# A change to a kernel

A Trainium2 kernel in raw Bass. Each change is traced through the code before it is run; then its result is given, and at the end why.

## The inputs

From the reference program:

~~~python
kernel_name = 'mk_seq_preln_d1_jaxref_r4_b50cec'
_drawn_inputs = setup_inputs
def setup_inputs(seed: int=0):
    np.random.seed(seed)
    _w = jnp.asarray
    def _L0_attn_setup():
        import jax, jax.numpy as jnp
        import numpy as np
        DIM = 256
        H = 16
        DH = DIM // H
        def _l2norm(a):
            n = jnp.linalg.norm(a, axis=-1, keepdims=True)
            return a / jnp.maximum(n, 1e-12)
        key = jax.random.key(seed)
        ks = jax.random.split(key, 6)
        B, T = (4, 1024)
        s = 0.02
        return {'x': jax.random.normal(ks[0], (B, T, DIM), jnp.float32), 'Wqkv': jax.random.normal(ks[1], (3 * DIM, DIM), jnp.float32) * s, 'Wg': jax.random.normal(ks[2], (H, DIM), jnp.float32) * s, 'bg': jnp.zeros((H,), jnp.float32), 'Wb': jax.random.normal(ks[3], (H, DIM), jnp.float32) * s, 'bb': jnp.zeros((H,), jnp.float32), 'Wout': jax.random.normal(ks[4], (DIM, DIM), jnp.float32) * s}
    _L0_attn_in = _L0_attn_setup()
    def _L0_ffn_setup():
        import jax, jax.numpy as jnp
        import numpy as np
        BLOCK = 16
        _GRID = jnp.array([0.0, 0.5, 1.0, 1.5, 2.0, 3.0, 4.0, 6.0], dtype=jnp.float32)
        _MID = jnp.array([0.25, 0.75, 1.25, 1.75, 2.5, 3.5, 5.0], dtype=jnp.float32)
        def fp4_quant_dequant(x):
            shape = x.shape
            xb = x.reshape(shape[:-1] + (shape[-1] // BLOCK, BLOCK))
            scale = jnp.max(jnp.abs(xb), axis=-1, keepdims=True) / 6.0
            scale = jnp.maximum(scale, jnp.float32(1e-12))
            xn = xb / scale
            idx = jnp.searchsorted(_MID, jnp.abs(xn))
            q = _GRID[idx] * jnp.sign(xn) * scale
            return q.reshape(shape)
        def fp4_linear(x, w):
            xq = fp4_quant_dequant(x)
            wq = fp4_quant_dequant(w)
            return jnp.einsum('bsk,nk->bsn', xq, wq)
        key = jax.random.key(seed)
        k1, k2, k3, k4 = jax.random.split(key, 4)
        H, I = (256, 704)
        x = jax.random.normal(k1, (4, 1024, H), dtype=jnp.float32)
        w_gate = jax.random.normal(k2, (I, H), dtype=jnp.float32) * 0.02
        w_up = jax.random.normal(k3, (I, H), dtype=jnp.float32) * 0.02
        w_down = jax.random.normal(k4, (H, I), dtype=jnp.float32) * 0.02
        return {'x': x, 'w_gate': w_gate, 'w_up': w_up, 'w_down': w_down}
    _L0_ffn_in = _L0_ffn_setup()
    _d = {'L0_attn_x': _L0_attn_in['x'], 'L0_attn_Wqkv': _L0_attn_in['Wqkv'], 'L0_attn_Wg': _L0_attn_in['Wg'], 'L0_attn_bg': _L0_attn_in['bg'], 'L0_attn_Wb': _L0_attn_in['Wb'], 'L0_attn_bb': _L0_attn_in['bb'], 'L0_attn_Wout': _L0_attn_in['Wout'], 'L0_ffn_w_gate': _L0_ffn_in['w_gate'], 'L0_ffn_w_up': _L0_ffn_in['w_up'], 'L0_ffn_w_down': _L0_ffn_in['w_down']}
    _x0 = _d['L0_attn_x']
    _d['L0_attn_x'] = jax.random.normal(jax.random.fold_in(jax.random.key(seed), 1), (8, 1024, 256), dtype=_x0.dtype)
    del _x0
    return _d
def setup_inputs(seed=0):
    import zlib
    import numpy as np
    out = dict(_drawn_inputs(seed))
    spreads = {'L0_attn_bg': (0.0, 0.8), 'L0_attn_bb': (0.0, 0.8)}
    factors = {'L0_attn_Wqkv': 3.701, 'L0_attn_Wg': 8.0, 'L0_attn_Wb': 8.0, 'L0_attn_Wout': 3.663}
    for name, (base, spread) in spreads.items():
        noise = np.random.default_rng([zlib.crc32(name.encode()), seed]).standard_normal(out[name].shape)
        drawn = base * np.exp(spread * noise) if base else spread * noise
        out[name] = jnp.asarray(drawn.astype(out[name].dtype))
    for name, factor in factors.items():
        out[name] = (out[name] * factor).astype(out[name].dtype)
    return out
~~~

## The kernel

This version passes the check below.

~~~python
from contextlib import ExitStack
import concourse.bass as bass
from concourse import mybir
F32 = mybir.dt.float32
I32 = mybir.dt.int32
ALU = mybir.AluOpType
ACT = mybir.ActivationFunctionType
AX_X = mybir.AxisListType.X
P = 128
FP4_BLOCK = 16
LN_EPS = 1e-5
NORM_FLOOR = 1e-24
MAGIC = float(2 ** 22)
MAG_BASE = 1.25
MAG_SLOPE = 0.16
RSQRT_BITS = 1597463007.0
NEWTON_STEPS = 3
TIE_DOWN = 1.0 - 2.0 ** -22
class Done:
    def __init__(self, eng, sem):
        self.eng, self.sem, self.n = eng, sem, 0
    def mark(self, ins):
        ins.then_inc(self.sem, 1)
        self.n += 1
        return self.n
    def wait(self, count):
        self.eng.wait_ge(self.sem, count)
    def step(self, ins):
        self.wait(self.mark(ins))
    def restart(self):
        self.wait(self.n)
        self.eng.sem_clear(self.sem)
def wait_past(eng, sem, count):
    if not isinstance(count, int) or count > 0:
        eng.wait_ge(sem, count)
def build(nc, x, w_proj, gate_bias, w_out, w_gu, w_down, out):
    NT, _, D = x.shape
    NPROJ = w_proj.shape[1]
    NG = gate_bias.shape[1]
    H = NG // 2
    DH = D // H
    B = P // H
    STEPS = P // B
    F2 = w_gu.shape[0]
    F = F2 // 2
    KC = D // P
    FULL = F // P
    FC = FULL + 1
    FR = F - FULL * P
    PIECE = F // 2
    GU_TILES = F2 // P
    assert D == KC * P and F2 % P == 0 and NPROJ == 3 * D + NG and PIECE <= 512 and NT % 2 == 0
    NF = 4 * DH + 1
    KA, Q, KB, V, AL = 0, DH, 2 * DH, 3 * DH, 4 * DH
    NB_X, NB_H = D // FP4_BLOCK, F // FP4_BLOCK
    feat_dram = nc.dram_tensor("feat_dram", [NT, P, H * NF], F32, kind="Internal").ap()
    o_dram = nc.dram_tensor("o_dram", [NT, P, H * DH], F32, kind="Internal").ap()
    with ExitStack() as ctx:
        def sb(name, shape):
            return ctx.enter_context(nc.sbuf_tensor(name, shape, F32))
        def sem(name):
            return ctx.enter_context(nc.semaphore(name))
        ident = sb("ident", [P, P])
        ones_row = sb("ones_row", [1, P])
        minus_half = sb("minus_half", [P, 2 * H])
        ln_eps = sb("ln_eps", [P, 1])
        inv_d = sb("inv_d", [P, 1])
        bias = sb("bias", [1, NG])
        wprojT = sb("wprojT", [P, KC, NPROJ])
        woutT = sb("woutT", [P, KC, D])
        wguT = sb("wguT", [P, KC, F2])
        wdT = sb("wdT", [P, FC, D])
        w_rows = sb("w_rows", [P, GU_TILES * D + KC * F])
        w_gu_rows = w_rows[:, 0:GU_TILES * D]
        w_down_rows = w_rows[:, GU_TILES * D:GU_TILES * D + KC * F]
        xa = sb("xa", [P, D])
        junk = sb("junk", [P, D])
        ln_a = sb("ln_a", [P, 6])
        xn_a = sb("xn_a", [P, D])
        xnT = sb("xnT", [P, KC, P])
        sq = sb("sq", [P, 2 * D])
        gates = sb("gates", [P, NG])
        minus_a = sb("minus_a", [P, H])
        ss = sb("ss", [P, 2 * H])
        rn = sb("rn", [P, 2 * H])
        newton = sb("newton", [P, 2 * H])
        rna = sb("rna", [P, H])
        rnb = sb("rnb", [P, H])
        feat = sb("feat", [P, H, NF])
        lane = sb("lane", [P, 2, STEPS, NF])
        S = sb("S", [P, 2, DH, DH])
        kprod = sb("kprod", [P, 2, STEPS, DH, DH + 1])
        qprod = sb("qprod", [P, 2, DH, DH])
        outer = sb("outer", [P, DH, DH])
        u = sb("u", [P, DH])
        o_lane = sb("o_lane", [P, 2, STEPS, DH])
        xc = sb("xc", [P, D])
        o_tok = sb("o_tok", [P, D])
        oT = sb("oT", [P, KC, P])
        x2 = sb("x2", [P, 2, D])
        ln_c = sb("ln_c", [P, 6])
        xn_c = sb("xn_c", [P, D])
        xq = sb("xq", [P, D])
        xqT = sb("xqT", [P, KC, P])
        gate = sb("gate", [P, F])
        hid = sb("hid", [P, F])
        hqT = sb("hqT", [P, FC, P])
        outb = sb("outb", [P, D])
        def quant_buffers(name, n):
            k = n // FP4_BLOCK
            return {"amax": sb(name + "_amax", [P, k]), "scale": sb(name + "_scale", [P, k]),
                    "inv": sb(name + "_inv", [P, k]), "r": sb(name + "_r", [P, n]), "m": sb(name + "_m", [P, n])}
        qx = quant_buffers("qx", D)
        qh = quant_buffers("qh", F)
        qw_gu = quant_buffers("qw_gu", GU_TILES * D)
        qw_down = quant_buffers("qw_down", KC * F)
        ps_qk, ps_vg, ps_tr, ps_g0, ps_g1, ps_u0, ps_u1, ps_y = (
            ctx.enter_context(nc.psum_tensor(n, [P, 512], F32))
            for n in ("ps_qk", "ps_vg", "ps_tr", "ps_g0", "ps_g1", "ps_u0", "ps_u1", "ps_y"))
        w_loaded = sem("w_loaded")
        wproj_loaded = sem("wproj_loaded")
        w_gu_loaded = sem("w_gu_loaded")
        w_down_loaded = sem("w_down_loaded")
        consts_ready = sem("consts_ready")
        w_scaled = sem("w_scaled")
        w_mag = sem("w_mag")
        w_quantised = sem("w_quantised")
        w_turned = sem("w_turned")
        w_kept = sem("w_kept")
        dve_done = (sem("dve_done_even"), sem("dve_done_odd"))
        act_done = sem("act_done")
        pool_done = sem("pool_done")
        xa_loaded = sem("xa_loaded")
        var_a = sem("var_a")
        rstd_a = sem("rstd_a")
        xn_a_ready = sem("xn_a_ready")
        xn_a_turned = sem("xn_a_turned")
        xnT_ready = sem("xnT_ready")
        projected = sem("projected")
        squared = sem("squared")
        gates_ready = sem("gates_ready")
        norms_ready = sem("norms_ready")
        scales_ready = sem("scales_ready")
        feat_ready = sem("feat_ready")
        feat_stored = sem("feat_stored")
        lane_loaded = sem("lane_loaded")
        v_placed = sem("v_placed")
        state_ready = sem("state_ready")
        recurred = sem("recurred")
        o_stored = sem("o_stored")
        o_loaded = sem("o_loaded")
        xc_loaded = sem("xc_loaded")
        o_turned = sem("o_turned")
        oT_ready = sem("oT_ready")
        y_ready = sem("y_ready")
        x2_ready = sem("x2_ready")
        rstd_c = sem("rstd_c")
        xn_c_ready = sem("xn_c_ready")
        x_scaled = sem("x_scaled")
        x_mag = sem("x_mag")
        xq_ready = sem("xq_ready")
        xq_turned = sem("xq_turned")
        xqT_ready = sem("xqT_ready")
        gu_ready = sem("gu_ready")
        silu_ready = sem("silu_ready")
        h_scaled = sem("h_scaled")
        h_mag = sem("h_mag")
        hq_ready = sem("hq_ready")
        hq_turned = sem("hq_turned")
        hqT_ready = sem("hqT_ready")
        down_ready = sem("down_ready")
        out_ready = sem("out_ready")
        out_stored = sem("out_stored")
        FFN_BANKS = (ps_g0, ps_g1, ps_u0, ps_u1)
        GU_GROUPS = [(c, j, min(4, GU_TILES - j)) for c in range(KC) for j in range(0, GU_TILES, 4)]
        block = ctx.enter_context(nc.Block())
        def over(ap, n):
            return ap.unsqueeze(2).broadcast_to([P, ap.shape[1], n])
        def blocks(ap):
            return ap.rearrange("p (k e) -> p k e", e=FP4_BLOCK)
        def turns(eng, turn, weights=None):
            turn(-1, 1)
            turn(0, 0)
            if weights:
                weights()
            turn(1, 1)
            with eng.Fori(1, NT // 2 - 1) as pair:
                turn(2 * pair, 0)
                turn(2 * pair + 1, 1)
            for n in range(NT - 2, NT + 2):
                turn(n, n & 1)
        def first(n):
            return isinstance(n, int) and n == -1
        def has(n, shift):
            return not isinstance(n, int) or 0 <= n + shift < NT
        @block.sync
        def _(sp):
            sp.dma_start(xa[:], x[0]).then_inc(xa_loaded, 16)
            sp.dma_start(wprojT[:], w_proj.rearrange("(c p) n -> p c n", p=P)).then_inc(wproj_loaded, 16)
            sp.dma_start(bias[:], gate_bias).then_inc(wproj_loaded, 16)
            sp.dma_start(w_gu_rows.rearrange("p (j k) -> p j k", k=D),
                         w_gu.rearrange("(j p) k -> p j k", p=P)).then_inc(w_gu_loaded, 16)
            sp.dma_start(w_down_rows.rearrange("p (j k) -> p j k", k=F),
                         w_down.rearrange("(j p) k -> p j k", p=P)).then_inc(w_down_loaded, 16)
            sp.dma_start(woutT[:], w_out.rearrange("(c p) n -> p c n", p=P)).then_inc(w_loaded, 16)
            def at(dram, n):
                return dram[n] if isinstance(n, int) else dram[bass.ds(n, 1)].rearrange("n p d -> (n p) d")
            def turn(n, parity):
                if has(n, -1):
                    sp.wait_ge(recurred, n)
                    sp.dma_start(at(o_dram, n - 1).rearrange("(t b) (h i) -> (b h) t i", b=B, h=H),
                                 o_lane[:, 1 - parity]).then_inc(o_stored, 16)
                    sp.wait_ge(o_stored, 16 * n)
                    wait_past(sp, o_turned, n - 1)
                    sp.dma_start(o_tok[:], at(o_dram, n - 1)).then_inc(o_loaded, 16)
                    wait_past(sp, y_ready, n - 1)
                    sp.dma_start(xc[:], at(x, n - 1)).then_inc(xc_loaded, 16)
                if has(n, 1):
                    sp.wait_ge(gates_ready, n + 2)
                    sp.wait_ge(feat_ready, n + 2)
                    sp.dma_start(at(feat_dram, n + 1), feat[:].rearrange("p h f -> p (h f)")).then_inc(feat_stored, 16)
                    sp.wait_ge(feat_stored, 16 * (n + 2))
                    sp.dma_start(lane[:, 1 - parity],
                                 at(feat_dram, n + 1).rearrange("(t b) (h f) -> (b h) t f", b=B, h=H)
                                 ).then_inc(lane_loaded, 16)
                if has(n, 2) and has(n, 1):
                    sp.wait_ge(xn_a_ready, n + 2)
                    sp.dma_start(xa[:], at(x, n + 2)).then_inc(xa_loaded, 16)
                if has(n, -2):
                    sp.wait_ge(out_ready, n - 1)
                    sp.dma_start(at(out, n - 2), outb[:]).then_inc(out_stored, 16)
            turns(sp, turn)
            sp.wait_ge(out_stored, 16 * NT)
        @block.gpsimd
        def _(pool):
            own = Done(pool, pool_done)
            own.mark(nc.gpsimd.memset(ident[:], 0.0))
            nc.gpsimd.memset(minus_half[:], -0.5).then_inc(consts_ready, 1)
            nc.gpsimd.memset(ln_eps[:], LN_EPS).then_inc(consts_ready, 1)
            nc.gpsimd.memset(inv_d[:], 1.0 / D).then_inc(consts_ready, 1)
            nc.gpsimd.memset(ones_row[:], 1.0).then_inc(consts_ready, 1)
            own.restart()
            own.n = 0
            nc.gpsimd.affine_select(out=ident[:], in_=ident[:], compare_op=ALU.not_equal, fill=1.0, base=0,
                                    pattern=[[-1, P]], channel_multiplier=1).then_inc(consts_ready, 1)
            pool.wait_ge(consts_ready, 5)
            def layer_norm_scale(own, ln, done):
                own.step(nc.gpsimd.tensor_tensor(ln[:, 2:3], ln[:, 1:2], inv_d[:], ALU.mult))
                own.step(nc.gpsimd.tensor_tensor(ln[:, 3:4], ln[:, 2:3], ln_eps[:], ALU.add))
                own.step(nc.gpsimd.tensor_tensor(ln[:, 4:5], ln[:, 3:4], minus_half[:, 0:1], ALU.pow))
                nc.gpsimd.tensor_tensor(ln[:, 5:6], ln[:, 0:1], ln[:, 4:5], ALU.mult).then_inc(done, 1)
            def turn(n, parity):
                own = Done(pool, pool_done)
                if has(n, 1):
                    pool.wait_ge(var_a, n + 2)
                    layer_norm_scale(own, ln_a, rstd_a)
                if has(n, -1):
                    pool.wait_ge(x2_ready, n)
                    layer_norm_scale(own, ln_c, rstd_c)
                if has(n, 1):
                    pool.wait_ge(norms_ready, n + 2)
                    for _ in range(NEWTON_STEPS):
                        own.step(nc.gpsimd.tensor_tensor(newton[:], ss[:], rn[:], ALU.mult))
                        own.step(nc.gpsimd.tensor_tensor(newton[:], newton[:], rn[:], ALU.mult))
                        own.step(nc.gpsimd.tensor_scalar(newton[:], newton[:], -0.5, 1.5, ALU.mult, ALU.add))
                        own.step(nc.gpsimd.tensor_tensor(rn[:], newton[:], rn[:], ALU.mult))
                    pool.wait_ge(gates_ready, n + 2)
                    nc.gpsimd.tensor_tensor(rna[:], rn[:, H:2 * H], minus_a[:], ALU.mult).then_inc(scales_ready, 1)
                    nc.gpsimd.tensor_tensor(rnb[:], rn[:, H:2 * H], gates[:, H:NG], ALU.mult).then_inc(scales_ready, 1)
                if own.n:
                    own.restart()
            turns(pool, turn)
        @block.scalar
        def _(act):
            def magnitude(q, n, scaled, mag, count):
                act.wait_ge(scaled, count)
                nc.scalar.activation(q["m"][:, 0:n], q["r"][:, 0:n], ACT.Square,
                                     scale=(MAG_SLOPE * MAGIC) ** 0.5).then_inc(mag, 1)
            def turned_wide(dst, banks):
                nc.scalar.copy(dst[:, 0:4, :], banks[0][:].rearrange("p (c n) -> p c n", n=P))
                nc.scalar.copy(dst[:, 4:5, :], banks[1][:, 0:P].rearrange("p (c n) -> p c n", n=P))
                return nc.scalar.copy(dst[0:FR, 5:6, :], banks[1][0:FR, P:2 * P].rearrange("p (c n) -> p c n", n=P))
            def weights():
                for g, (c, j, m) in enumerate(GU_GROUPS):
                    act.wait_ge(w_turned, g + 1)
                    nc.scalar.copy(wguT[:, c, j * P:(j + m) * P], FFN_BANKS[g % 4][:, 0:m * P]).then_inc(w_kept, 1)
                for j in range(KC):
                    g = len(GU_GROUPS) + j
                    act.wait_ge(w_turned, g + 1)
                    turned_wide(wdT[:, :, j * P:(j + 1) * P], FFN_BANKS[2 * j:2 * j + 2]).then_inc(w_kept, 1)
            def spread(own, src, ln, done):
                own.step(nc.scalar.activation(junk[:], src, ACT.Identity, accum_out=ln[:, 2:3]))
                own.step(nc.scalar.activation(ln[:, 0:1], ln[:, 2:3], ACT.Copy, scale=-1.0 / D))
                nc.scalar.activation(junk[:], src, ACT.Square, bias=ln[:, 0:1], accum_out=ln[:, 1:2]).then_inc(done, 1)
            def flat(ap):
                return ap.rearrange("p c n -> p (c n)")
            def turn(n, parity):
                own = Done(act, act_done)
                if has(n, 1):
                    act.wait_ge(xa_loaded, 16 * (n + 2))
                    spread(own, xa[:], ln_a, var_a)
                    act.wait_ge(rstd_a, n + 2)
                    nc.scalar.activation(xn_a[:], xa[:], ACT.Identity, scale=ln_a[:, 4:5],
                                         bias=ln_a[:, 5:6]).then_inc(xn_a_ready, 1)
                    act.wait_ge(xn_a_turned, n + 2)
                    nc.scalar.copy(flat(xnT[:]), ps_tr[:, 0:KC * P]).then_inc(xnT_ready, 1)
                if has(n, -2):
                    magnitude(qh, F, h_scaled, h_mag, n - 1)
                if has(n, 1):
                    act.wait_ge(projected, n + 2)
                    nc.scalar.activation(sq[:], ps_qk[:], ACT.Square).then_inc(squared, 1)
                    wait_past(act, feat_stored, 16 * (n + 1))
                    nc.scalar.copy(feat[:, :, V:V + DH], ps_vg[:, 0:D].rearrange("p (h j) -> p h j", h=H))
                    own.step(nc.scalar.activation(gates[:], ps_vg[:, D:D + NG], ACT.Sigmoid))
                    nc.scalar.activation(minus_a[:], gates[:, 0:H], ACT.Copy, scale=-1.0)
                    nc.scalar.copy(feat[:, :, AL:AL + 1], gates[:, 0:H].unsqueeze(2)).then_inc(gates_ready, 1)
                if has(n, -1):
                    act.wait_ge(o_turned, n)
                    nc.scalar.copy(flat(oT[:]), ps_tr[:, 0:KC * P]).then_inc(oT_ready, 1)
                    act.wait_ge(y_ready, n)
                    own.step(nc.scalar.copy(x2[:, 1 - parity], ps_tr[:, KC * P:KC * P + D]))
                    spread(own, x2[:, 1 - parity], ln_c, x2_ready)
                    act.wait_ge(rstd_c, n)
                    nc.scalar.activation(xn_c[:], x2[:, 1 - parity], ACT.Identity, scale=ln_c[:, 4:5],
                                         bias=ln_c[:, 5:6]).then_inc(xn_c_ready, 1)
                if has(n, -2):
                    act.wait_ge(hq_turned, n - 1)
                    turned_wide(hqT[:], FFN_BANKS).then_inc(hqT_ready, 1)
                    act.wait_ge(down_ready, n - 1)
                    wait_past(act, out_stored, 16 * (n - 2))
                    nc.scalar.copy(outb[:], ps_y[:, 0:D]).then_inc(out_ready, 1)
                if has(n, -1):
                    magnitude(qx, D, x_scaled, x_mag, n)
                    act.wait_ge(xq_turned, n)
                    nc.scalar.copy(flat(xqT[:]), ps_tr[:, 0:KC * P]).then_inc(xqT_ready, 1)
                if first(n):
                    magnitude(qw_gu, GU_TILES * D, w_scaled, w_mag, 1)
                    magnitude(qw_down, KC * F, w_scaled, w_mag, 2)
                if has(n, 1):
                    act.wait_ge(lane_loaded, 16 * (n + 2))
                    wait_past(act, recurred, n)
                    nc.scalar.copy(kprod[:, 1 - parity, :, :, DH], lane[:, 1 - parity, :, V:V + DH]).then_inc(v_placed, 1)
                if has(n, -1):
                    act.wait_ge(gu_ready, n)
                    nc.scalar.activation(gate[:, 0:PIECE], ps_g0[:, 0:PIECE], ACT.Silu)
                    nc.scalar.activation(gate[:, PIECE:F], ps_g1[:, 0:PIECE], ACT.Silu).then_inc(silu_ready, 1)
                if own.n:
                    own.restart()
            turns(act, turn, weights)
        @block.tensor
        def _(pe):
            def transposed(src):
                for c in range(KC):
                    last = nc.tensor.transpose(ps_tr[:, c * P:(c + 1) * P], src[:, c * P:(c + 1) * P], ident[:])
                return last
            def transposed_wide(src, banks):
                for c in range(FC):
                    w = P if c < FULL else FR
                    bank = banks[c // 4]
                    last = nc.tensor.transpose(bank[0:w, (c % 4) * P:(c % 4 + 1) * P], src[:, c * P:c * P + w], ident[:])
                return last
            pe.wait_ge(consts_ready, 5)
            pe.wait_ge(wproj_loaded, 32)
            def weights():
                pe.wait_ge(w_quantised, 1)
                for g, (c, j0, m) in enumerate(GU_GROUPS):
                    wait_past(pe, w_kept, g - 3)
                    for j in range(j0, j0 + m):
                        last = nc.tensor.transpose(FFN_BANKS[g % 4][:, (j - j0) * P:(j - j0 + 1) * P],
                                                   w_gu_rows[:, j * D + c * P:j * D + (c + 1) * P], ident[:])
                    last.then_inc(w_turned, 1)
                pe.wait_ge(w_quantised, 2)
                pe.wait_ge(w_kept, len(GU_GROUPS))
                for j in range(KC):
                    transposed_wide(w_down_rows[:, j * F:(j + 1) * F], FFN_BANKS[2 * j:2 * j + 2]).then_inc(w_turned, 1)
                pe.wait_ge(w_kept, len(GU_GROUPS) + KC)
                pe.wait_ge(w_loaded, 16)
            def turn(n, parity):
                if has(n, 1):
                    pe.wait_ge(xn_a_ready, n + 2)
                    wait_past(pe, xqT_ready, n - 1)
                    transposed(xn_a).then_inc(xn_a_turned, 1)
                    pe.wait_ge(xnT_ready, n + 2)
                    wait_past(pe, feat_ready, n + 1)
                    for c in range(KC):
                        nc.tensor.matmul(ps_qk[:], xnT[:, c, :], wprojT[:, c, 0:2 * D], start=(c == 0),
                                         stop=(c == KC - 1))
                    wait_past(pe, gates_ready, n + 1)
                    for c in range(KC):
                        nc.tensor.matmul(ps_vg[:, 0:D + NG], xnT[:, c, :], wprojT[:, c, 2 * D:NPROJ],
                                         start=(c == 0), stop=False)
                    nc.tensor.matmul(ps_vg[:, D:D + NG], ones_row[:], bias[:], start=False,
                                     stop=True).then_inc(projected, 1)
                if has(n, -1):
                    pe.wait_ge(o_loaded, 16 * n)
                    if has(n, 1):
                        pe.wait_ge(xnT_ready, n + 2)
                    transposed(o_tok).then_inc(o_turned, 1)
                    pe.wait_ge(xc_loaded, 16 * n)
                    pe.wait_ge(oT_ready, n)
                    y = ps_tr[:, KC * P:KC * P + D]
                    nc.tensor.matmul(y, ident[:], xc[:], start=True, stop=False)
                    for c in range(KC):
                        last = nc.tensor.matmul(y, oT[:, c, :], woutT[:, c, :], start=False, stop=(c == KC - 1))
                    last.then_inc(y_ready, 1)
                if has(n, -2):
                    pe.wait_ge(hq_ready, n - 1)
                    transposed_wide(hid, FFN_BANKS).then_inc(hq_turned, 1)
                    wait_past(pe, out_ready, n - 2)
                    pe.wait_ge(hqT_ready, n - 1)
                    nc.tensor.matmul(ps_y[:, 0:D], ident[:], x2[:, parity], start=True, stop=False)
                    for c in range(FC):
                        w = P if c < FULL else FR
                        last = nc.tensor.matmul(ps_y[:, 0:D], hqT[0:w, c, :], wdT[0:w, c, :], start=False,
                                                stop=(c == FC - 1))
                    last.then_inc(down_ready, 1)
                if has(n, -1):
                    pe.wait_ge(xq_ready, n)
                    transposed(xq).then_inc(xq_turned, 1)
                    pe.wait_ge(xqT_ready, n)
                    for i, bank in enumerate(FFN_BANKS):
                        for c in range(KC):
                            last = nc.tensor.matmul(bank[:, 0:PIECE], xqT[:, c, :],
                                                    wguT[:, c, i * PIECE:(i + 1) * PIECE], start=(c == 0),
                                                    stop=(c == KC - 1))
                    last.then_inc(gu_ready, 1)
            turns(pe, turn, weights)
        @block.vector
        def _(dve):
            def block_max(q, src, n):
                return nc.vector.tensor_reduce(q["amax"][:, 0:n // FP4_BLOCK], blocks(src), AX_X, ALU.max,
                                               apply_absolute_value=True)
            def block_scale(q, n):
                k = n // FP4_BLOCK
                return nc.vector.tensor_scalar(q["scale"][:, 0:k], q["amax"][:, 0:k], 1.0 / 6.0, 1e-12,
                                               ALU.mult, ALU.max)
            def block_inverse(q, n):
                k = n // FP4_BLOCK
                return nc.vector.reciprocal(q["inv"][:, 0:k], q["scale"][:, 0:k])
            def to_grid(q, src, n):
                return nc.vector.scalar_tensor_tensor(blocks(q["r"][:, 0:n]), blocks(src), TIE_DOWN,
                                                      over(q["inv"][:, 0:n // FP4_BLOCK], FP4_BLOCK),
                                                      ALU.mult, ALU.mult)
            def add_magic(q, n):
                return nc.vector.scalar_tensor_tensor(q["r"][:, 0:n], q["m"][:, 0:n], MAG_BASE * MAGIC,
                                                      q["r"][:, 0:n], ALU.add, ALU.add)
            def take_magic(q, n):
                return nc.vector.scalar_tensor_tensor(q["r"][:, 0:n], q["m"][:, 0:n], MAG_BASE * MAGIC,
                                                      q["r"][:, 0:n], ALU.add, ALU.subtract, reverse1=True)
            def from_grid(q, dst, n):
                return nc.vector.tensor_tensor(blocks(dst), blocks(q["r"][:, 0:n]),
                                               over(q["scale"][:, 0:n // FP4_BLOCK], FP4_BLOCK), ALU.mult)
            own = Done(dve, dve_done[0])
            own.mark(nc.vector.memset(S[:, 0], 0.0))
            own.restart()
            def turn(n, parity):
                own = Done(dve, dve_done[parity])
                ended = {}
                def keep(name, ins):
                    ended[name] = own.mark(ins)
                def w_max(q, rows, n, loaded):
                    dve.wait_ge(loaded, 16)
                    keep("w_max", block_max(q, rows, n))
                def w_grid(q, rows, n):
                    own.wait(ended["w_max"])
                    own.step(block_scale(q, n))
                    own.step(block_inverse(q, n))
                    to_grid(q, rows, n).then_inc(w_scaled, 1)
                def w_add(q, n, count):
                    dve.wait_ge(w_mag, count)
                    keep("w_add", add_magic(q, n))
                def w_take(q, n):
                    own.wait(ended["w_add"])
                    keep("w_take", take_magic(q, n))
                def w_out(q, rows, n):
                    if "w_take" in ended:
                        own.wait(ended["w_take"])
                    from_grid(q, rows, n).then_inc(w_quantised, 1)
                def hidden(i):
                    if i == 0:
                        dve.wait_ge(silu_ready, n - 1)
                    part = slice(i * PIECE, (i + 1) * PIECE)
                    keep("hidden", nc.vector.tensor_tensor(hid[:, part], (ps_u0, ps_u1)[i][:, 0:PIECE],
                                                           gate[:, part], ALU.mult))
                def h_max():
                    own.wait(ended["hidden"])
                    keep("h_max", block_max(qh, hid[:], F))
                def h_scale():
                    own.wait(ended["h_max"])
                    keep("h_scale", block_scale(qh, F))
                def h_inverse():
                    own.wait(ended["h_scale"])
                    keep("h_inverse", block_inverse(qh, F))
                def h_grid():
                    own.wait(ended["h_inverse"])
                    to_grid(qh, hid[:], F).then_inc(h_scaled, 1)
                def h_add():
                    dve.wait_ge(h_mag, n - 1)
                    keep("h_add", add_magic(qh, F))
                def h_take():
                    own.wait(ended["h_add"])
                    keep("h_take", take_magic(qh, F))
                def h_out():
                    own.wait(ended["h_take"])
                    from_grid(qh, hid[:], F).then_inc(hq_ready, 1)
                def norm_sums():
                    dve.wait_ge(squared, n + 2)
                    wait_past(dve, scales_ready, 2 * (n + 1))
                    keep("norm_sums", nc.vector.tensor_reduce(ss[:], sq[:].rearrange("p (k j) -> p k j", j=DH),
                                                              AX_X, ALU.add))
                def norm_floor():
                    own.wait(ended["norm_sums"])
                    keep("norm_floor", nc.vector.tensor_scalar(ss[:], ss[:], NORM_FLOOR, None, ALU.max))
                def norm_guess():
                    own.wait(ended["norm_floor"])
                    nc.vector.tensor_scalar(rn[:].bitcast(I32), ss[:].bitcast(I32), -0.5, RSQRT_BITS, ALU.mult,
                                            ALU.add).then_inc(norms_ready, 1)
                def feature(at, cols, scales, last=False):
                    if at == Q:
                        dve.wait_ge(scales_ready, 2 * (n + 2))
                    ins = nc.vector.tensor_tensor(feat[:, :, at:at + DH],
                                                  ps_qk[:, cols:cols + D].rearrange("p (h j) -> p h j", h=H),
                                                  over(scales, DH), ALU.mult)
                    if last:
                        ins.then_inc(feat_ready, 1)
                    else:
                        own.mark(ins)
                def x_max():
                    dve.wait_ge(xn_c_ready, n)
                    keep("x_max", block_max(qx, xn_c[:], D))
                def x_scale():
                    own.wait(ended["x_max"])
                    keep("x_scale", block_scale(qx, D))
                def x_inverse():
                    own.wait(ended["x_scale"])
                    keep("x_inverse", block_inverse(qx, D))
                def x_grid():
                    own.wait(ended["x_inverse"])
                    to_grid(qx, xn_c[:], D).then_inc(x_scaled, 1)
                def x_add():
                    dve.wait_ge(x_mag, n)
                    keep("x_add", add_magic(qx, D))
                def x_take():
                    own.wait(ended["x_add"])
                    keep("x_take", take_magic(qx, D))
                def x_out():
                    own.wait(ended["x_take"])
                    from_grid(qx, xq[:], D).then_inc(xq_ready, 1)
                places = {}
                if has(n, -2):
                    places.update({(0, 1): lambda: hidden(0), (1, 0): lambda: hidden(1), (1, 1): h_max,
                                   (2, 0): h_scale, (2, 1): h_inverse, (3, 0): h_grid, (4, 1): h_add, (5, 0): h_take,
                                   (5, 1): h_out})
                if has(n, 1):
                    places.update({(4, 0): norm_sums, (6, 0): norm_floor, (6, 1): norm_guess,
                                   (9, 0): lambda: feature(Q, 0, rn[:, 0:H]),
                                   (9, 1): lambda: feature(KA, D, rna[:]),
                                   (10, 0): lambda: feature(KB, D, rnb[:], last=True)})
                if has(n, -1):
                    places.update({(7, 0): x_max, (7, 1): x_scale, (8, 0): x_inverse, (8, 1): x_grid,
                                   (10, 1): x_add, (11, 0): x_take, (11, 1): x_out})
                GU, DOWN = GU_TILES * D, KC * F
                if first(n):
                    places.update({(0, 0): lambda: w_max(qw_gu, w_gu_rows, GU, w_gu_loaded),
                                   (7, 0): lambda: w_grid(qw_gu, w_gu_rows, GU),
                                   (11, 0): lambda: w_max(qw_down, w_down_rows, DOWN, w_down_loaded),
                                   (11, 1): lambda: w_grid(qw_down, w_down_rows, DOWN),
                                   (12, 0): lambda: w_add(qw_gu, GU, 1), (12, 1): lambda: w_take(qw_gu, GU)})
                if isinstance(n, int) and n == 0:
                    places.update({(0, 1): lambda: w_out(qw_gu, w_gu_rows, GU), (2, 0): lambda: w_add(qw_down, DOWN, 2),
                                   (2, 1): lambda: w_take(qw_down, DOWN),
                                   (3, 0): lambda: w_out(qw_down, w_down_rows, DOWN)})
                def filler(s, place):
                    if (s, place) in places:
                        places[s, place]()
                def free(s, place):
                    return (s, place) not in places
                def row(s, at):
                    return lane[:, parity, s, at:at + DH]
                def over_rows(ap, rows=DH):
                    return ap.unsqueeze(1).broadcast_to([P, rows, DH])
                ALL, UPPER, LOWER = slice(0, DH), slice(0, DH // 2), slice(DH // 2, DH)
                def q_product(q_of, i):
                    par, s = q_of
                    return own.mark(nc.vector.tensor_tensor(
                        qprod[:, s % 2, i], S[:, (s + 1) % 2, i], over_rows(lane[:, par, s, Q:Q + DH], i.stop - i.start), ALU.mult))
                def q_sums(q_of, i, product):
                    par, s = q_of
                    own.wait(product)
                    ins = nc.vector.tensor_reduce(o_lane[:, par, s, i], qprod[:, s % 2, i], AX_X, ALU.add)
                    if s == STEPS - 1 and i.stop == DH:
                        ins.then_inc(recurred, 1)
                    else:
                        own.mark(ins)
                def step(s):
                    q_of = (parity, s - 1) if s else (1 - parity, STEPS - 1) if has(n, -1) else None
                    places_free = (free(s, 0) + free(s, 1)) if q_of else 0
                    kp = kprod[:, parity, s]
                    product = own.mark(nc.vector.tensor_tensor(kp[:, :, 0:DH], S[:, s % 2], over_rows(row(s, KA)),
                                                               ALU.mult))
                    if q_of:
                        q_ended = q_product(q_of, UPPER if places_free else ALL)
                    own.wait(product)
                    sums = own.mark(nc.vector.tensor_reduce(u[:], kp, AX_X, ALU.add))
                    if q_of and not places_free:
                        q_sums(q_of, ALL, q_ended)
                    if places_free == 1:
                        q_ended = q_product(q_of, LOWER)
                    if places_free == 2:
                        q_sums(q_of, UPPER, q_ended)
                    own.wait(sums)
                    product = own.mark(nc.vector.tensor_tensor(outer[:], over(u[:], DH), over_rows(row(s, KB)), ALU.mult))
                    filler(s, 0)
                    if places_free == 1 and free(s, 0):
                        q_sums(q_of, ALL, q_ended)
                    if places_free == 2:
                        q_ended = q_product(q_of, LOWER)
                    own.wait(product)
                    update = nc.vector.scalar_tensor_tensor(
                        S[:, (s + 1) % 2], S[:, s % 2], lane[:, parity, s, AL:AL + 1], outer[:], ALU.mult, ALU.add)
                    if s < STEPS - 1:
                        update = own.mark(update)
                    else:
                        update.then_inc(state_ready, 1)
                    filler(s, 1)
                    if places_free == 1 and free(s, 1):
                        q_sums(q_of, ALL, q_ended)
                    if places_free == 2:
                        q_sums(q_of, LOWER, q_ended)
                    if s < STEPS - 1:
                        own.wait(update)
                if has(n, 0):
                    dve.wait_ge(v_placed, n + 1)
                    wait_past(dve, o_stored, 16 * (n - 1))
                if has(n, -1):
                    dve.wait_ge(state_ready, n)
                if has(n, 0):
                    for s in range(STEPS):
                        step(s)
                        if s == 2:
                            dve.sem_clear(dve_done[1 - parity])
                else:
                    if has(n, -1):
                        q_of = (1 - parity, STEPS - 1)
                        q_sums(q_of, ALL, q_product(q_of, ALL))
                    for s, place in sorted(places):
                        filler(s, place)
                    own.wait(own.n)
                    dve.sem_clear(dve_done[1 - parity])
            turns(dve, turn)
def kernel(**inputs):
    import numpy as _np
    import concourse.bacc as _bacc
    from concourse import mybir as _mybir
    from concourse.bass_utils import run_bass_kernel_spmd as _run
    i = {k: _np.asarray(v) for k, v in inputs.items()}
    x = i["L0_attn_x"]
    b, t, d = x.shape
    steps = 128 // b
    laid = {
        "x": x.reshape(b, t // steps, steps, d).transpose(1, 2, 0, 3).reshape(t // steps, 128, d),
        "w_proj": _np.concatenate([i["L0_attn_Wqkv"], i["L0_attn_Wg"], i["L0_attn_Wb"]], 0).T,
        "gate_bias": _np.concatenate([i["L0_attn_bg"], i["L0_attn_bb"]])[None],
        "w_out": i["L0_attn_Wout"].T,
        "w_gu": _np.concatenate([i["L0_ffn_w_gate"], i["L0_ffn_w_up"]], 0),
        "w_down": i["L0_ffn_w_down"],
    }
    nc = _bacc.Bacc("TRN2", target_bir_lowering=False, num_devices=1)
    arrays, args = {}, []
    for name, a in laid.items():
        a = _np.ascontiguousarray(a)
        arrays[f"in_{name}"] = a
        args.append(nc.dram_tensor(f"in_{name}", a.shape, _mybir.dt.from_np(a.dtype), kind="ExternalInput").ap())
    res = nc.dram_tensor("out_dram", laid["x"].shape, _mybir.dt.float32, kind="ExternalOutput").ap()
    build(nc, *args, res)
    r = _run(nc, [arrays], core_ids=[0])
    got = r.results[0]["out_dram"].reshape(t // steps, steps, b, d)
    return _np.ascontiguousarray(got.transpose(2, 0, 1, 3)).reshape(b, t, d)
~~~

## The check

Each version is built for the chip and then run in the instruction-level simulator with its race detector on. The run must end, and the outputs must be finite and agree with the reference within bounds. A version can fail by a data race, a semaphore race, a deadlock, NaN or inf, wrong values, a read of memory that it has not written, or a refusal by the build. The simulator fills memory that was never written with NaN and refuses most reads of bytes that still belong to an earlier tile.

## Change 1, to the kernel above

~~~diff
--- before.py
+++ after.py
@@ -41,6 +41,7 @@
     DH = D // H
     B = P // H
     STEPS = P // B
+    HALF = STEPS // 2
     F2 = w_gu.shape[0]
     F = F2 // 2
     KC = D // P
@@ -90,7 +91,7 @@
         lane = sb("lane", [P, 2, STEPS, NF])
         S = sb("S", [P, 2, DH, DH])
         kprod = sb("kprod", [P, 2, STEPS, DH, DH + 1])
-        qprod = sb("qprod", [P, 2, DH, DH])
+        qprod = sb("qprod", [P, 2, HALF, DH, DH])
         outer = sb("outer", [P, DH, DH])
         u = sb("u", [P, DH])
         o_lane = sb("o_lane", [P, 2, STEPS, DH])
@@ -146,7 +147,9 @@
         lane_loaded = sem("lane_loaded")
         v_placed = sem("v_placed")
         state_ready = sem("state_ready")
-        recurred = sem("recurred")
+        qprod_ready = sem("qprod_ready")
+        o_summed = sem("o_summed")
+        o_ready = sem("o_ready")
         o_stored = sem("o_stored")
         o_loaded = sem("o_loaded")
         xc_loaded = sem("xc_loaded")
@@ -171,6 +174,7 @@
         down_ready = sem("down_ready")
         out_ready = sem("out_ready")
         out_stored = sem("out_stored")
+        ps_o = ps_y[:, D:D + STEPS * DH]
         FFN_BANKS = (ps_g0, ps_g1, ps_u0, ps_u1)
         GU_GROUPS = [(c, j, min(4, GU_TILES - j)) for c in range(KC) for j in range(0, GU_TILES, 4)]
         block = ctx.enter_context(nc.Block())
@@ -207,7 +211,7 @@
                 return dram[n] if isinstance(n, int) else dram[bass.ds(n, 1)].rearrange("n p d -> (n p) d")
             def turn(n, parity):
                 if has(n, -1):
-                    sp.wait_ge(recurred, n)
+                    sp.wait_ge(o_ready, n)
                     sp.dma_start(at(o_dram, n - 1).rearrange("(t b) (h i) -> (b h) t i", b=B, h=H),
                                  o_lane[:, 1 - parity]).then_inc(o_stored, 16)
                     sp.wait_ge(o_stored, 16 * n)
@@ -302,6 +306,11 @@
                     act.wait_ge(rstd_a, n + 2)
                     nc.scalar.activation(xn_a[:], xa[:], ACT.Identity, scale=ln_a[:, 4:5],
                                          bias=ln_a[:, 5:6]).then_inc(xn_a_ready, 1)
+                if has(n, -1):
+                    act.wait_ge(o_summed, 2 * n)
+                    wait_past(act, o_stored, 16 * (n - 2))
+                    nc.scalar.copy(o_lane[:, 1 - parity].rearrange("p t i -> p (t i)"), ps_o).then_inc(o_ready, 1)
+                if has(n, 1):
                     act.wait_ge(xn_a_turned, n + 2)
                     nc.scalar.copy(flat(xnT[:]), ps_tr[:, 0:KC * P]).then_inc(xnT_ready, 1)
                 if has(n, -2):
@@ -338,7 +347,7 @@
                     magnitude(qw_down, KC * F, w_scaled, w_mag, 2)
                 if has(n, 1):
                     act.wait_ge(lane_loaded, 16 * (n + 2))
-                    wait_past(act, recurred, n)
+                    wait_past(act, state_ready, n)
                     nc.scalar.copy(kprod[:, 1 - parity, :, :, DH], lane[:, 1 - parity, :, V:V + DH]).then_inc(v_placed, 1)
                 if has(n, -1):
                     act.wait_ge(gu_ready, n)
@@ -375,7 +384,17 @@
                     transposed_wide(w_down_rows[:, j * F:(j + 1) * F], FFN_BANKS[2 * j:2 * j + 2]).then_inc(w_turned, 1)
                 pe.wait_ge(w_kept, len(GU_GROUPS) + KC)
                 pe.wait_ge(w_loaded, 16)
+            def o_sums(half, ready, copied):
+                pe.wait_ge(qprod_ready, ready)
+                wait_past(pe, o_ready, copied)
+                products = qprod[:, half].rearrange("p t i j -> p (t i) j")
+                for j in range(DH):
+                    last = nc.tensor.matmul(ps_o[:, half * HALF * DH:(half + 1) * HALF * DH], ident[:],
+                                            products[:, :, j], start=(j == 0), stop=(j == DH - 1))
+                last.then_inc(o_summed, 1)
             def turn(n, parity):
+                if has(n, -1):
+                    o_sums(1, 2 * n, n - 1)
                 if has(n, 1):
                     pe.wait_ge(xn_a_ready, n + 2)
                     wait_past(pe, xqT_ready, n - 1)
@@ -407,6 +426,8 @@
                     pe.wait_ge(hq_ready, n - 1)
                     transposed_wide(hid, FFN_BANKS).then_inc(hq_turned, 1)
                     wait_past(pe, out_ready, n - 2)
+                    if has(n, -1):
+                        pe.wait_ge(o_ready, n)
                     pe.wait_ge(hqT_ready, n - 1)
                     nc.tensor.matmul(ps_y[:, 0:D], ident[:], x2[:, parity], start=True, stop=False)
                     for c in range(FC):
@@ -414,6 +435,10 @@
                         last = nc.tensor.matmul(ps_y[:, 0:D], hqT[0:w, c, :], wdT[0:w, c, :], start=False,
                                                 stop=(c == FC - 1))
                     last.then_inc(down_ready, 1)
+                if has(n, 0):
+                    if has(n, -2):
+                        pe.wait_ge(out_ready, n - 1)
+                    o_sums(0, 2 * n + 1, n)
                 if has(n, -1):
                     pe.wait_ge(xq_ready, n)
                     transposed(xq).then_inc(xq_turned, 1)
@@ -573,48 +598,31 @@
                 def filler(s, place):
                     if (s, place) in places:
                         places[s, place]()
-                def free(s, place):
-                    return (s, place) not in places
                 def row(s, at):
                     return lane[:, parity, s, at:at + DH]
                 def over_rows(ap, rows=DH):
                     return ap.unsqueeze(1).broadcast_to([P, rows, DH])
-                ALL, UPPER, LOWER = slice(0, DH), slice(0, DH // 2), slice(DH // 2, DH)
-                def q_product(q_of, i):
-                    par, s = q_of
-                    return own.mark(nc.vector.tensor_tensor(
-                        qprod[:, s % 2, i], S[:, (s + 1) % 2, i], over_rows(lane[:, par, s, Q:Q + DH], i.stop - i.start), ALU.mult))
-                def q_sums(q_of, i, product):
-                    par, s = q_of
-                    own.wait(product)
-                    ins = nc.vector.tensor_reduce(o_lane[:, par, s, i], qprod[:, s % 2, i], AX_X, ALU.add)
-                    if s == STEPS - 1 and i.stop == DH:
-                        ins.then_inc(recurred, 1)
+                def q_product(tile, par, s):
+                    if s % HALF == 0:
+                        wait_past(dve, o_summed, 2 * tile - 1 + s // HALF)
+                    ins = nc.vector.tensor_tensor(qprod[:, s // HALF, s % HALF], S[:, (s + 1) % 2],
+                                                  over_rows(lane[:, par, s, Q:Q + DH]), ALU.mult)
+                    if s % HALF == HALF - 1:
+                        ins.then_inc(qprod_ready, 1)
                     else:
                         own.mark(ins)
                 def step(s):
-                    q_of = (parity, s - 1) if s else (1 - parity, STEPS - 1) if has(n, -1) else None
-                    places_free = (free(s, 0) + free(s, 1)) if q_of else 0
-                    kp = kprod[:, parity, s]
-                    product = own.mark(nc.vector.tensor_tensor(kp[:, :, 0:DH], S[:, s % 2], over_rows(row(s, KA)),
-                                                               ALU.mult))
-                    if q_of:
-                        q_ended = q_product(q_of, UPPER if places_free else ALL)
+                    product = own.mark(nc.vector.tensor_tensor(kprod[:, parity, s, :, 0:DH], S[:, s % 2],
+                                                               over_rows(row(s, KA)), ALU.mult))
+                    if s:
+                        q_product(n, parity, s - 1)
+                    elif has(n, -1):
+                        q_product(n - 1, 1 - parity, STEPS - 1)
                     own.wait(product)
-                    sums = own.mark(nc.vector.tensor_reduce(u[:], kp, AX_X, ALU.add))
-                    if q_of and not places_free:
-                        q_sums(q_of, ALL, q_ended)
-                    if places_free == 1:
-                        q_ended = q_product(q_of, LOWER)
-                    if places_free == 2:
-                        q_sums(q_of, UPPER, q_ended)
+                    sums = own.mark(nc.vector.tensor_reduce(u[:], kprod[:, parity, s], AX_X, ALU.add))
                     own.wait(sums)
                     product = own.mark(nc.vector.tensor_tensor(outer[:], over(u[:], DH), over_rows(row(s, KB)), ALU.mult))
                     filler(s, 0)
-                    if places_free == 1 and free(s, 0):
-                        q_sums(q_of, ALL, q_ended)
-                    if places_free == 2:
-                        q_ended = q_product(q_of, LOWER)
                     own.wait(product)
                     update = nc.vector.scalar_tensor_tensor(
                         S[:, (s + 1) % 2], S[:, s % 2], lane[:, parity, s, AL:AL + 1], outer[:], ALU.mult, ALU.add)
@@ -623,15 +631,10 @@
                     else:
                         update.then_inc(state_ready, 1)
                     filler(s, 1)
-                    if places_free == 1 and free(s, 1):
-                        q_sums(q_of, ALL, q_ended)
-                    if places_free == 2:
-                        q_sums(q_of, LOWER, q_ended)
                     if s < STEPS - 1:
                         own.wait(update)
                 if has(n, 0):
                     dve.wait_ge(v_placed, n + 1)
-                    wait_past(dve, o_stored, 16 * (n - 1))
                 if has(n, -1):
                     dve.wait_ge(state_ready, n)
                 if has(n, 0):
@@ -641,8 +644,7 @@
                             dve.sem_clear(dve_done[1 - parity])
                 else:
                     if has(n, -1):
-                        q_of = (1 - parity, STEPS - 1)
-                        q_sums(q_of, ALL, q_product(q_of, ALL))
+                        q_product(n - 1, 1 - parity, STEPS - 1)
                     for s, place in sorted(places):
                         filler(s, place)
                     own.wait(own.n)
~~~

### Trace

1. The hunks in order.
 - `HALF = STEPS // 2`.
 - `qprod` grows to `[P, 2, HALF, DH, DH]`.
 - Semaphore `recurred` goes. `qprod_ready`, `o_summed` and `o_ready` come.
 - `ps_o = ps_y[:, D:D + STEPS * DH]`.
 - SP waits on `o_ready`.
 - ACT copies `ps_o` to `o_lane`.
 - The ACT wait before the `kprod` V column becomes `state_ready`.
 - PE gains `o_sums` at the start of a turn (half 1) and after the down projection (half 0), and the down projection gains a wait on `o_ready`.
 - DVE loses `q_sums`, `free`, the half slices and the wait on `o_stored`. `q_product` is rewritten. The tail turn calls it once.

2. Shapes and space. x is (8, 1024, 256), so NT = 64, STEPS = 16, HALF = 8, DH = 16. `ps_o` is columns 256:512 of a 512-column fp32 bank, which exactly fills it. `qprod` goes from 2048 to 16384 bytes per partition. All SBUF tensors together come to 45770 fp32 words, or 183080 bytes, with `kprod` at 8704 words and `qw_gu` at 6160 the largest. The Trainium skill's SBUF page gives about 208 KiB usable, so there is ample room.

3. Operand legality and values.
 - `products` is `[P, 128, 16]`, and `products[:, :, j]` is 128 columns at step 16 in SBUF. It is a moving operand with partitions in dim 0.
 - The output is 128 fp32 columns in one bank.
 - With `ident` stationary, column t*16+i accumulates the sum over j of S[i,j]·q[j], which the removed reduce computed.
 - The ACT copy takes `[P, 256]` from PSUM into a contiguous `o_lane` view.
 - `q_product` has three `[P, 16, 16]` operands in SBUF, all starting at partition 0.

4. Counts of `qprod_ready`. Tile t increments at s = 7 (to 2t+1) and s = 15 (to 2t+2). PE half 0 in turn n waits for 2n+1. Half 1 in turn n, for tile n-1, waits for 2n. Tile 0 gives 1 and 2; tile 30 gives 61 and 62; tile 63 gives 127 and 128, the last from the tail turn 64. These all match. Products s = 0..6 increment `dve_done`, not this semaphore: are they finished when s = 7 reports? The product of s = 6 is issued in step 7, before that step's `sums`. `own.wait(sums)` follows, with a count that includes it, so it is complete before step 8 issues s = 7. The same holds for 8..14, where step 15's waits cover s = 14.

5. Reuse of `qprod`. `o_summed` is 2t+1 after tile t's half 0 and 2t+2 after half 1. At s = 0 of tile t DVE waits `2 * tile - 1`, which is tile t-1's half 0. At s = 8 it waits 2t, which is tile t-1's half 1. For tile 0 the counts are -1 and 0, and `wait_past` skips them; nothing has read the buffer yet. Both waits come before the first write of their half. Matmuls complete in order, so the increment on j = 15 covers all sixteen reads.

6. Does the unmarked `q_product` (s = 7 or 15) leave `S` open to overwriting? For s = 7 it reads S[0] in step 8, and S[0] is next written by step 9's update. In between, `own.wait(sums)` of step 8 waits on an instruction issued after that product. The skill's DVE notes call the queue one in-order queue, and the TensorE page calls ACT/DVE strict FIFO, so the later completion covers the earlier read. For s = 15, S[0] is read in step 0 and rewritten in step 1, behind the same kind of wait. The read itself follows `dve.wait_ge(state_ready, n)`, so it sees the final state.

7. `dve_done` clears. The last own mark of a running turn is step 15's `outer` product, which is waited on. The product of s = 14 has a lower count. The s = 15 product marks `qprod_ready`, and nothing lands on the old semaphore after step 2's clear. Tail turns do `own.wait(own.n)`. The clears stay ordered.

8. `lane`. In turn n SP overwrites `lane[:, 1 - parity]`, whose last reader is tile n-1's s = 15 product in turn n. SP first waits `o_ready` n, which is ACT's copy after `o_summed` 2n, which is PE after `qprod_ready` 2n, which is that product. The chain holds. In turns -1 and 0 neither slot has been used.

9. `kprod` V column. The new wait `state_ready` n means tile n-1's last update has finished. That update was issued after a wait on its `outer` product, itself after the wait on the reduce that read `kprod`. The q product does not touch `kprod`, so the weaker wait is enough.

10. `o_lane`. In turn n ACT writes slot 1-parity, last used by tile n-3. Its store brings `o_stored` to 16(n-2), exactly the awaited count. SP waits for each store in full before the next, so two stores never share that count. SP reads only after `o_ready` n.

11. Bank `ps_y`: can PE write while ACT reads any part of it? The PSUM page warns that different columns still collide.
 - Half 1 in turn n: the previous turn's half 0 waited `out_ready` n-2, so the last `outb` copy is over. The previous `ps_o` copy is over by `o_ready` n-1.
 - Down in turn n: it waits `o_ready` n, so the `ps_o` copy has finished, and `out_ready` n-2.
 - Half 0 in turn n: it waits `out_ready` n-1, the copy of this turn's down, and `o_ready` n.
 - Turn 1 has no down and skips the first of these. Turn 64 runs half 1 and then down behind `o_ready` 64. Turn 65 has only down, and no `ps_o` reader is left.
 - ACT reads `ps_o` only after both halves. PE's next write there waits on its increment.

12. Accumulation bits. `start` at j = 0 clears the bits of the whole bank. By the PSUM page, data stays and only an open group suffers. Each sixteen-matmul group closes before another starts, and down is likewise contiguous. Half 0 sits in columns 256:384 when half 1 starts, and keeps its data. Down writes only columns 0:256.

13. Cycle through the new waits in turn n. DVE step 0 needs `v_placed` n+1 from ACT's turn n-1, then releases `qprod_ready` 2n. PE runs half 1 and ACT copies, before ACT needs `xn_a_turned`. ACT has already released `xn_a_ready`, so PE continues to the transpose. SP can then store and load o, and PE reaches down. Down needs `hq_ready` (DVE step 5), `o_ready` and `hqT_ready`, none behind half 0.

14. Half 0 needs DVE step 8. Its fillers before that need `silu_ready` n-1, `squared`, `h_mag` and `xn_c_ready` n. All of them come from PE and ACT work placed before half 0. PE's wait on `out_ready` n-1 needs ACT's `outb` copy, which needs only `down_ready` and an old store. DVE steps 10 and 11 supply `xq_ready`, which PE wants only afterwards. DVE step 1 wants `o_summed` 2n-1 from PE's turn n-1, already past. Step 9 wants 2n, released at the start of turn n. No cycle closes.

15. First turns. In turn 0 half 0 waits `qprod_ready` 1, from DVE step 8. DVE's fillers there need `w_mag` 2 and `squared` 2, not PE's `weights()`, which follows. In turn 1 DVE step 9 waits for PE after `weights()`, which needs `w_quantised` 2 (already produced by turn 0) and ACT's copies. ACT's turn 0 ends with `v_placed`, fed by SP after `feat_ready` 2 in DVE step 10. No loop. No use of `recurred` or `free` remains.

16. The riskiest access is PE's write to columns 256:384 beside ACT's read of columns 0:256 of one bank. It is closed by `pe.wait_ge(out_ready, n - 1)`, and the reverse case by `pe.wait_ge(o_ready, n)`. Counts, reuse, bits and startup all close. What remains is a small change in summation order ahead of the fp4 rounding. The forecast is a pass.

Verdict before the run: it passes the check (chance of passing: 88 in 100).

### Result

The version passed the check.

## Why change 1 passed

A near version failed with a data race:

~~~text
PsumBankConflict: PSUM bank conflict (core 0): Activation READ(ps_y) and the earlier PE WRITE(ps_y) both use PSUM bank 7, partitions 0-31, and nothing orders them: the earlier instruction is PE instruction #169 and engine Activation is only synchronized with PE instructions through #159.
Prior Instruction I-1133 :  PE Matmult out=[dt.float32@ps_y_set+256:[[512, 128], [1, 128]]] in=[dt.float32@qprod_set+9:[[4096, 128], [16, 128]], dt.float32@ident_set:[[128, 128], [1, 128]]] start_tensor_calc=False stop_tensor_calc=False tile_size=(128, 128) tile_position=(0, 0) 
[cut]
~~~

From that version to this one:

~~~diff
--- before.py
+++ after.py
@@ -427,4 +427,6 @@
                     transposed_wide(hid, FFN_BANKS).then_inc(hq_turned, 1)
                     wait_past(pe, out_ready, n - 2)
+                    if has(n, -1):
+                        pe.wait_ge(o_ready, n)
                     pe.wait_ge(hqT_ready, n - 1)
                     nc.tensor.matmul(ps_y[:, 0:D], ident[:], x2[:, parity], start=True, stop=False)
@@ -435,4 +437,6 @@
                     last.then_inc(down_ready, 1)
                 if has(n, 0):
+                    if has(n, -2):
+                        pe.wait_ge(out_ready, n - 1)
                     o_sums(0, 2 * n + 1, n)
                 if has(n, -1):
~~~

The tightest place is PSUM bank `ps_y`. The down projection writes columns 0:256 and ACT copies them to `outb`, while PE's half 0 then writes columns 256:384 of the same bank. The PSUM page of the Trainium skill gives the deciding rule: two engines on one bank and quadrant collide even at disjoint columns. The line that keeps it right is `pe.wait_ge(out_ready, n - 1)` before `o_sums(0, 2 * n + 1, n)`.

The near version lacked that wait. Its message names a PE write at `ps_y_set+256` with input `qprod_set+9`. That is half 0 at j = 9, since half 1 would start at column 384 and at `qprod` element 2048. The ACT instruction is cut, but the counts name it. PE #169 is j = 9, so half 0 starts at #160, and #159 is the last matmul of the down projection in turn 2. ACT is synchronized through exactly that one, which makes it the `outb` copy: a later `ps_o` copy waits on `o_summed`, and this turn's is over through `wait_past(pe, o_ready, copied)`. Of PE's work the copy waits only for `down_ready`, which says nothing about the half 0 matmuls issued after it.

The kernel before the change had no second writer of `ps_y`, so `wait_past(pe, out_ready, n - 2)` was enough there. The other direction, down against the `ps_o` copy, is also ordered by `pe.wait_ge(o_loaded, 16 * n)`, because SP stores only after `o_ready` n.

On a chip the near version's overlap could raise `PSUM_COLLISION` and lose data (not run).

The trace in hindsight. The forecast was right. Step 11 decided it: it named the columns as no protection, and took both directions through turns n, 1, 64 and 65. Step 16 picked the access that the near version's message reports.

Recounted: 45770 words are 183080 bytes; `qprod_ready` ends at 128 for tile 63; `o_summed` is 2t+1 and 2t+2; `o_stored` 16(n-2) covers tile n-3.

The pass settles, in the simulator, the value doubt over summation order before fp4 rounding and the absence of a cycle in steps 13 to 15. It does not show how the chip behaves (not run). No step rested on left-out lines.

To carry over. When a change gives the free columns of a PSUM bank to a second matmul group, check that each engine's read of any part of the bank is ordered against the next PE write to it, in both directions, whatever the columns.
